# A change to a kernel

A Trainium2 kernel in raw Bass. Each change is traced through the code before it is run; then its result is given, and at the end why.

## The inputs

From the reference program:

~~~python
kernel_name = 'mk_adaln_ffn_d2_seqx_r8_c5d1bc'
~~~

The reference program's inputs, by name, type and shape:

~~~text
x: float32 [64, 32, 512]
cond_128: float32 [64, 128]
fside_S_0: float32 [32]
L0_cond_W0: float32 [128, 128]
L0_cond_b0: float32 [128]
L0_cond_W1: float32 [128, 128]
L0_cond_b1: float32 [128]
L0_cond_W2: float32 [128, 8]
L0_cond_b2: float32 [8]
L0_cond_weight: float32 [8, 32, 32, 1]
L0_cond_bias_k: float32 [8, 32]
L0_ffn_gate_w: float32 [8, 512]
L0_ffn_base_w: float32 [512, 512]
L0_ffn_base_b: float32 [512]
L0_ffn_lora_A: float32 [8, 16, 512]
L0_ffn_lora_B: float32 [8, 512, 16]
L1_cond_weight: float32 [32, 8, 9]
L1_cond_c_weight: float32 [32, 128]
L1_ffn_router_w: float32 [4, 512]
L1_ffn_A: float32 [4, 16, 512]
L1_ffn_B: float32 [4, 512, 16]
~~~

## The kernel

This version passes the check below. Parts that the changes do not touch are left out, as marked.

~~~python
from contextlib import ExitStack
import concourse.bass as bass
from concourse import mybir
F32 = mybir.dt.float32
F32R = mybir.dt.float32r
ALU = mybir.AluOpType
ACT = mybir.ActivationFunctionType
AX_X = mybir.AxisListType.X
P = 128
G = 4
TG = 4
C = 32
BT = P // C
D = 512
DC = D // P
NB = 64
TT = G * TG
TOK = TG * P
K0 = 8
E0 = 8
E1 = 4
R = 16
ER0 = E0 * R
ER1 = E1 * R
LG = ER0 + E0
WX = LG + D
HX = LG + P
PJ = ER1 + E1
QE, QO = 5, 4
NE, NO = QE * PJ, QO * PJ
TAPS = QE + QO
KB = 64 + K0
SCALE0 = 32.0 / 16.0
SCALE1 = 16.0 / 16.0 ** 0.5
A_COND, A_W0, A_W1, A_W2, A_B0, A_B1, A_B2, A_MB, A_N = 0, 64, 192, 320, 328, 329, 330, 338, 466
S_CTX, S_FS, S_BB, S_N = 0, 128, 129, 133
def two_layer_mixer(nc: bass.Bass, xT, early, wrep, lgw, wT, lbT, az, tapw, b1T, side, out):
    with ExitStack() as ctx:
        def sb(name, shape, dt=F32):
            return ctx.enter_context(nc.sbuf_tensor(name, shape, dt))
        def sem(name):
            return ctx.enter_context(nc.semaphore(name))
        ident = sb("ident", [P, P])
        ones = sb("ones", [P, P])
        ones_r = sb("ones_r", [P, P], F32R)
# ... lines 46 to 51 left out
        x1T = sb("x1T", [P, 2, DC, TOK])
        x1_flat = x1T[:, :, :, :].rearrange("p a c n -> p a (c n)")
        wT_s = x1_flat[:, 0, :].rearrange("p (c o) -> p c o", c=DC)
        az_s = x1_flat[:, 1, 0:4 * NE].rearrange("p (m h e) -> p m h e", m=2, h=2)
# ... lines 56 to 61 left out
        ZF_CHUNKS = -(-2 * TAPS * PJ // TOK)
# ... lines 63 to 80 left out
        attT = sb("attT", [K0, NB])
        mixT = sb("mixT", [P, TT, BT, C])
        mixbias = sb("mixbias", [P, TT])
        ctxbias = sb("ctxbias", [P, TT])
        lg_sum = sb("lg_sum", [P, LG])
        pj_sum = sb("pj_sum", [P, PJ])
        row_w = sb("row_w", [P, D], F32R)
        row_b = sb("row_b", [96, TOK], F32R)
        xw_h = sb("xw_h", [P, DC, WX], F32R)
        xw_l = sb("xw_l", [P, DC, WX], F32R)
        base_h, base_l = xw_h[:, :, LG:WX], xw_l[:, :, LG:WX]
        lb_h = sb("lb_h", [P, D], F32R)
        lb_l = sb("lb_l", [P, D], F32R)
        sw_h = sb("sw_h", [P, 2, NE], F32R)
# ... lines 95 to 103 left out
        xT_s = sb("xT_s", [P, 2, DC, TOK])
# ... lines 105 to 107 left out
        lgs, p0 = xp[:, :, 0:LG], xp[:, :, LG:WX]
# ... lines 109 to 114 left out
        xs_flat = xs[:, :, :, :].rearrange("p a h n -> p (a h n)")
# ... lines 116 to 124 left out
        def x_parts(g):
            return (xTh, xTl) if g else (x1Th, x1Tl)
        def x1_parts(i):
            return (x1Th, x1Tl) if i < G - 1 else (xTh, xTl)
        def sum_parts(i):
            return (xsh, xsl) if i < G - 1 else (xw_h[:, 0:2, 0:TOK], xw_l[:, 0:2, 0:TOK])
# ... lines 131 to 134 left out
        def gate_tiles(n, e):
            return dict(top=sb(f"top{n}", [P, TG]),
                        above=above[:, 0:TG * e * 2 * e].rearrange("p (t e s f) -> p t e s f", t=TG, s=2, f=e),
                        eq=eq[:, 0:TG * e * e].rearrange("p (t e f) -> p t e f", t=TG, f=e), rank=sb(f"rank{n}", [P, TG, e]),
                        dif=sb(f"dif{n}", [P, TG, e]), ex=sb(f"ex{n}", [P, TG, e]),
                        kept=sb(f"kept{n}", [P, TG, e]), tot=sb(f"tot{n}", [P, TG]),
                        inv=sb(f"inv{n}", [P, TG]), w=sb(f"w{n}", [P, TG, e]))
        gate0 = gate_tiles(0, E0)
        gate1 = gate_tiles(1, E1)
        ps = ctx.enter_context(nc.psum_tensor("ps", [P, 8, 512], F32))
        Y = (0, 1, 0, 1)
        DLT = (0, 1, 2, 3)
        XLG = (0, 1)
        LGM = (6, 0)
        P0 = (2, 3, 4, 5)
        LWT, PJB, MWT = 6, 7, 7
        RING = (2, 3, 4, 5)
        HID, ATT, LGS, BSUM = 7, 6, 5, 1
        attT_b = ps[0:K0, 6, 0:NB]
        mixb_b = ps[:, 6, 0:NB]
        ctx_b = ps[:, 6, NB:2 * NB]
        attb_b = ps[:, 7, 0:TT * K0]
        psum_b = ps[:, 7, 0:PJ]
        def ring(t, k):
            return RING[(3 * t + "SUV".index(k)) % len(RING)]
        def cols(t):
            return slice(t * P, (t + 1) * P)
        def lg_cols(t):
            return slice(t % 2 * LG, (t % 2 + 1) * LG)
        consts, const_step, place_step, place_ok, warm_ok, zero_ok = (
            sem(n) for n in ("consts", "const_step", "place_step", "place_ok", "warm_ok", "zero_ok"))
        in_early, in_wrep, in_lgw, in_side, in_lb, in_az, in_tap, in_b1 = (
            sem(f"in_{n}") for n in ("early", "wrep", "lgw", "side", "lb", "az", "tap", "b1"))
        in_base = [sem(f"in_base{c}") for c in range(DC)]
        xT_in = [[sem(f"xT_in{a}{c}") for c in range(DC)] for a in range(2)]
# ... lines 170 to 172 left out
        attb_mm, attT_mm, attT_ok, prod_ok, agg_ok, mix_ok, mixb_mm, mixb_ok, obc_ok, obc_hi, obc_lo = (
            sem(n) for n in ("attb_mm", "attT_mm", "attT_ok", "prod_ok", "agg_ok", "mix_ok",
                             "mixb_mm", "mixb_ok", "obc_ok", "obc_hi", "obc_lo"))
        base_hi, base_lo, lb_hi, lb_lo, dif_ok, suv_hi, suv_lo, tap_hi, tap_lo, b1_hi, b1_lo = (
            sem(n) for n in ("base_hi", "base_lo", "lb_hi", "lb_lo", "dif_ok", "suv_hi", "suv_lo",
                             "tap_hi", "tap_lo", "b1_hi", "b1_lo"))
        lgsum_mm, lgsum_ok, bsum_mm, bsum_hi, bsum_lo, ctx_mm, ctx_ok, pjsum_mm, pjsum_ok, pj_ctx_ok = (
            sem(n) for n in ("lgsum_mm", "lgsum_ok", "bsum_mm", "bsum_hi", "bsum_lo", "ctx_mm", "ctx_ok",
                             "pjsum_mm", "pjsum_ok", "pj_ctx_ok"))
        x_hi, x_lo, xl_mm, xl_ok, xa_mm, xa_ok, p0_mm, p0_ok, lg_mm, lg_ok, lgw_hi, lgw_lo = (
            sem(n) for n in ("x_hi", "x_lo", "xl_mm", "xl_ok", "xa_mm", "xa_ok", "p0_mm", "p0_ok", "lg_mm", "lg_ok",
                             "lgw_hi", "lgw_lo"))
        gate0_step, dif0_ok, ex0_ok, lw_ok, lwT_mm, lwT_hi, lwT_lo = (
            sem(n) for n in ("gate0_step", "dif0_ok", "ex0_ok", "lw_ok", "lwT_mm", "lwT_hi", "lwT_lo"))
        y_mm, x1_ok, x1_hi, x1_lo, xs_ok, xs_hi, xs_lo = (
            sem(n) for n in ("y_mm", "x1_ok", "x1_hi", "x1_lo", "xs_ok", "xs_hi", "xs_lo"))
# ... lines 189 to 193 left out
        MIX_STEPS = (1, 2, 4, 6)
        attb = attb_b.rearrange("p (t k) -> p t k", k=K0)
        def mw_half(where, half, a):
            rows = slice(half * ER1, (half + 1) * ER1)
            if where is ps:
                return ps[rows, MWT, 0:TG // 2 * P].rearrange("p (q n) -> p q n", n=P)
            return mwT[rows, :].rearrange("p (q a n) -> p q a n", a=2, n=P)[:, :, a, :]
        def x1_part(i, n):
            hi, lo = x1_parts(i)
            if i < G - 1:
                return x1T[:, i % 2, :, cols(n)], hi[:, :, cols(n)], lo[:, :, cols(n)]
            return x1T[:, i % 2, n, :], hi[:, n, :], lo[:, n, :]
        def sum_part(i, n):
            hi, lo = sum_parts(i)
            if i < G - 1:
                pair = x1T[:, i % 2, :, cols(n)].rearrange("p (h s) n -> p h s n", s=2)
                return pair[:, :, 0, :], pair[:, :, 1, :], xs[:, n % 2, :, :], hi[:, :, cols(n)], lo[:, :, cols(n)]
            return x1T[:, i % 2, 2 * n, :], x1T[:, i % 2, 2 * n + 1, :], xs_last[:, n, :], hi[:, n, :], lo[:, n, :]
# ... lines 212 to 214 left out
            def load_xT(g, c):
                sp.dma_start(xT_s[:, g % 2, c, :], xT[g, :, c, :]).then_inc(xT_in[g % 2][c], 16)
# ... lines 217 to 244 left out
        def _(pool):
            nc.gpsimd.memset(warm[:, :], 0.0).then_inc(warm_ok, 1)
            nc.gpsimd.memset(ident[:, :], 0.0).then_inc(const_step, 1)
            nc.gpsimd.memset(ones_r[:, :].bitcast(F32), 1.0).then_inc(consts, 1)
            pool.wait_ge(const_step, 1)
            nc.gpsimd.affine_select(out=ident[:, :], in_=ident[:, :], compare_op=ALU.not_equal, fill=1.0,
                                    base=0, pattern=[[-1, P]], channel_multiplier=1).then_inc(consts, 1)
            nc.gpsimd.memset(ones[:, :], 1.0).then_inc(consts, 1)
            nc.gpsimd.memset(lower[:, :, :], 1.0).then_inc(const_step, 1)
            pool.wait_ge(const_step, 2)
            nc.gpsimd.affine_select(out=lower[:, :, :], in_=lower[:, :, :], compare_op=ALU.is_gt, fill=0.0,
                                    base=0, pattern=[[1, E0], [-1, E0]], channel_multiplier=0).then_inc(consts, 1)
            nc.gpsimd.memset(mixT[:, :, :, :].rearrange("p t j o -> p (t j o)"), 0.0).then_inc(zero_ok, 1)
            nc.gpsimd.memset(row_b[:, :].bitcast(F32), 0.0).then_inc(zero_ok, 1)
            def bias_rows(g):
                if g == 1:
                    pool.wait_ge(obc_hi, 2)
                    pool.wait_ge(obc_lo, 1)
                elif g:
                    pool.wait_ge(xs_lo, TG * g)
                b0 = g * TG * BT
                nc.gpsimd.tensor_tensor(obc, attT[:, b0:b0 + TG * BT].unsqueeze(2).to_broadcast([K0, TG * BT, C]),
                                        early_s[0:K0, A_MB:A_MB + C].unsqueeze(1).to_broadcast([K0, TG * BT, C]),
                                        ALU.mult).then_inc(obc_ok, 1)
            def context(g):
                nc.gpsimd.tensor_tensor(pj_ctx[:, :, :], pj_sum[:, :].unsqueeze(1).to_broadcast([P, TG, PJ]),
                                        ctxbias[:, TG * g:TG * (g + 1)].unsqueeze(2).to_broadcast([P, TG, PJ]),
                                        ALU.mult).then_inc(pj_ctx_ok, 1)
            def x_low(g, c):
                pool.wait_ge(x_hi, DC * g + c + 1)
                hi, lo = x_parts(g)
                nc.gpsimd.tensor_tensor(lo[:, c, :], xT_s[:, g % 2, c, :], hi[:, c, :].bitcast(F32),
                                        ALU.subtract).then_inc(x_lo, 1)
            def z_low(p, t):
                pool.wait_ge(ze_hi, TG * p + t + 1)
                nc.gpsimd.tensor_tensor(zl[:, t, 0:QE, :].rearrange("p k e -> p (k e)"), zf[:, t % 2, 0:NE],
                                        zh[:, t, 0:QE, :].bitcast(F32).rearrange("p k e -> p (k e)"),
                                        ALU.subtract).then_inc(ze_lo, 1)
                pool.wait_ge(zo_hi, TG * p + t + 1)
                nc.gpsimd.tensor_tensor(zl[:, t, QE:TAPS, :].rearrange("p k e -> p (k e)"), zf[:, t % 2, NE:NE + NO],
                                        zh[:, t, QE:TAPS, :].bitcast(F32).rearrange("p k e -> p (k e)"),
                                        ALU.subtract).then_inc(zo_lo, 1)
            def x1_low(i, n):
                pool.wait_ge(x1_hi, TG * i + n + 1)
                full, hi, lo = x1_part(i, n)
                nc.gpsimd.tensor_tensor(lo, full, hi.bitcast(F32), ALU.subtract).then_inc(x1_lo, 1)
            def shifted_low(n, lo, full, hi):
                pool.wait_ge(suv_hi, n)
                nc.gpsimd.tensor_tensor(lo, full, hi.bitcast(F32), ALU.subtract).then_inc(suv_lo, 1)
# ... lines 294 to 303 left out
            for c in range(DC):
                x_low(1, c)
            pool.wait_ge(dif_ok, 1)
            shifted_low(2, uw_l[:, :, :], ue[:, :, :], uw_h[:, :, :])
            pool.wait_ge(dif_ok, 2)
            shifted_low(3, vw_l[:, :, :], ud, vw_h[:, :, :])
            bias_rows(1)
            pool.wait_ge(tap_hi, 1)
            nc.gpsimd.tensor_tensor(tap_l[:, :, :].rearrange("p k c -> p (k c)"), tapw_s,
                                    tap_h[:, :, :].bitcast(F32).rearrange("p k c -> p (k c)"),
                                    ALU.subtract).then_inc(tap_lo, 1)
            pool.wait_ge(b1_hi, 1)
            nc.gpsimd.tensor_tensor(b1_l[:, :], b1T_s, b1_h[:, :].bitcast(F32), ALU.subtract).then_inc(b1_lo, 1)
            pool.wait_ge(lw_ok, 2)
            for t in range(TG):
                x1_low(0, t)
            pool.wait_ge(ctx_ok, 1)
            pool.wait_ge(pjsum_ok, 1)
            pool.wait_ge(mix_ok, BT * G)
            context(0)
            for i in range(1, G):
                p, n = i - 1, i + 1
                if n < G:
                    for c in range(DC):
                        x_low(n, c)
                    for t in range(TG):
                        z_low(p, t)
                        x1_low(i, t)
                    bias_rows(n)
                else:
                    for c in range(DC):
                        x1_low(i, c)
                    for t in range(TG):
                        z_low(p, t)
                pool.wait_ge(pj_ok, i)
                context(i)
            for t in range(TG - 1):
                z_low(G - 1, t)
        @block.scalar
        def _(act):
# ... lines 344 to 346 left out
            def x_high(g, c):
                act.wait_ge(xT_in[g % 2][c], 16 * (g // 2 + 1))
                if g > 1 and c == 0:
                    act.wait_ge(p0_mm, TG * g)
                nc.scalar.activation(x_parts(g)[0][:, c, :], xT_s[:, g % 2, c, :], ACT.Copy).then_inc(x_hi, 1)
            def xl_out(half):
                act.wait_ge(xl_mm, half + 1)
                nc.scalar.activation(lgs[:, 2 * half:2 * half + 2, :],
                                     ps[:, XLG[half], 0:2 * LG].rearrange("p (t e) -> p t e", e=LG),
                                     ACT.Copy).then_inc(xl_ok, 1)
            def xa_out(g, t):
                act.wait_ge(xa_mm, TG * (g - 1) + t + 1)
                if t == 0:
                    act.wait_ge(lw_ok, g)
                    act.wait_ge(y_mm, DC * (g - 1) + 1)
                nc.scalar.activation(xp[:, t, 0:HX], ps[:, P0[t], 0:HX], ACT.Copy).then_inc(xa_ok, 1)
            def p0_out(g, t):
                act.wait_ge(p0_mm, TG * g + t + 1)
                if g == 0:
                    if t == 0:
                        act.wait_ge(agg_ok, 1)
                    nc.scalar.activation(p0[:, t, :], ps[:, P0[t], :], ACT.Copy).then_inc(p0_ok, 1)
                else:
                    nc.scalar.activation(xp[:, t, HX:WX], ps[:, P0[t], 0:WX - HX], ACT.Copy).then_inc(p0_ok, 1)
            def s_out(p, t):
                act.wait_ge(s_mm, TG * p + t + 1)
                if TG * p + t >= 2:
                    act.wait_ge(zo_ok, TG * p + t - 1)
                nc.scalar.activation(s_sb[:, t % 2, :], ps[:, ring(t, "S"), 0:NE], ACT.Copy).then_inc(s_ok, 1)
            def z_high(p, t):
                act.wait_ge(ze_ok, TG * p + t + 1)
                if p and t == 0:
                    act.wait_ge(pj_mm, p)
                nc.scalar.activation(zh[:, t, 0:QE, :].rearrange("p k e -> p (k e)"), zf[:, t % 2, 0:NE],
                                     ACT.Copy).then_inc(ze_hi, 1)
                act.wait_ge(zo_ok, TG * p + t + 1)
                nc.scalar.activation(zh[:, t, QE:TAPS, :].rearrange("p k e -> p (k e)"), zf[:, t % 2, NE:NE + NO],
                                     ACT.Copy).then_inc(zo_hi, 1)
            def gate_exp(i, g, dif_ok, ex_ok):
                act.wait_ge(dif_ok, i + 1)
                nc.scalar.activation(g["ex"][:, :, :], g["dif"][:, :, :], ACT.Exp).then_inc(ex_ok, 1)
            def lwT_high(i):
                act.wait_ge(lwT_mm, i + 1)
                nc.scalar.activation(lwTh[:, :], ps[:, LWT, :], ACT.Copy).then_inc(lwT_hi, 1)
            def x1_high(i, n):
                if i < G - 1:
                    act.wait_ge(x1_ok, DC * (i + 1))
                    if i:
                        act.wait_ge(v_mm, TG * (i - 1) + n + 1)
                else:
                    act.wait_ge(x1_ok, DC * i + n + 1)
                    act.wait_ge(p0_mm, TG * G)
                full, hi, lo = x1_part(i, n)
                nc.scalar.activation(hi, full, ACT.Copy).then_inc(x1_hi, 1)
            def sums_high(i, n):
                act.wait_ge(xs_ok, TG * i + n + 1)
                even, odd, full, hi, lo = sum_part(i, n)
                nc.scalar.activation(hi, full, ACT.Copy).then_inc(xs_hi, 1)
            def mwT_high(p):
                act.wait_ge(mwT_mm, p + 1)
                for a in range(2):
                    nc.scalar.activation(mw_half(mwT, 0, a), mw_half(ps, a, a), ACT.Copy).then_inc(mwT_hi, 1)
            def bias_high(g):
                act.wait_ge(obc_ok, g + 1)
                if g:
                    act.wait_ge(y_mm, DC * g)
                for r in (0, 64):
                    nc.scalar.activation(row_b[r:r + K0, :], xs_flat[0:K0, :], ACT.Copy).then_inc(obc_hi, 1)
            def mix_place(g):
                act.wait_ge(agg_ok, MIX_STEPS[g])
                for j in range(BT):
                    rows = slice(j * C, (j + 1) * C)
                    nc.scalar.activation(mixT[rows, TG * g:TG * (g + 1), j, :], agg[rows, TG * g:TG * (g + 1), :],
                                         ACT.Copy).then_inc(mix_ok, 1)
            def base_high(c):
                act.wait_ge(in_base[c], 16)
                nc.scalar.activation(base_h[:, c, :], wT_s[:, c, :], ACT.Copy).then_inc(base_hi, 1)
            act.wait_ge(in_early, 16)
            act.wait_ge(h1_mm, 1)
# ... lines 426 to 446 left out
            xl_out(1)
            nc.scalar.activation(xw_h[:, :, 0:LG], lgw_s[:, :, :], ACT.Copy).then_inc(lgw_hi, 1)
            act.wait_ge(zero_ok, 1)
            mix_place(0)
            act.wait_ge(in_az, 16)
            nc.scalar.activation(sw_h[:, :, :], az_s[:, 1, :, :], ACT.Copy).then_inc(suv_hi, 1)
            act.wait_ge(zero_ok, 2)
            bias_high(0)
            act.wait_ge(dif_ok, 1)
            nc.scalar.activation(uw_h[:, :, :], ue[:, :, :], ACT.Copy).then_inc(suv_hi, 1)
            act.wait_ge(in_lb, 16)
            nc.scalar.activation(lb_h[:, :], lbT_s, ACT.Copy).then_inc(lb_hi, 1)
            act.wait_ge(dif_ok, 2)
            nc.scalar.activation(vw_h[:, :, :], ud, ACT.Copy).then_inc(suv_hi, 1)
            gate_exp(0, gate0, dif0_ok, ex0_ok)
            act.wait_ge(bsum_mm, 1)
            nc.scalar.activation(row_w[:, :], ps[:, BSUM, :], ACT.Copy).then_inc(bsum_hi, 1)
            for c in range(DC):
                x_high(1, c)
            act.wait_ge(in_tap, 16)
            nc.scalar.activation(tap_h[:, :, :].rearrange("p k c -> p (k c)"), tapw_s, ACT.Copy).then_inc(tap_hi, 1)
            act.wait_ge(in_b1, 16)
            nc.scalar.activation(b1_h[:, :], b1T_s, ACT.Copy).then_inc(b1_hi, 1)
            lwT_high(0)
            for t in range(TG):
                p0_out(0, t)
            for g in range(1, G):
                mix_place(g)
            for t in range(TG):
                xa_out(1, t)
            bias_high(1)
            act.wait_ge(pjsum_mm, 1)
            nc.scalar.activation(pj_sum[:, :], psum_b, ACT.Copy).then_inc(pjsum_ok, 1)
            for t in range(TG):
                x1_high(0, t)
            gate_exp(1, gate0, dif0_ok, ex0_ok)
            p0_out(1, 0)
            p0_out(1, 1)
            sums_high(0, 0)
            sums_high(0, 1)
            p0_out(1, 2)
            lwT_high(1)
            p0_out(1, 3)
            sums_high(0, 2)
            sums_high(0, 3)
            for i in range(1, G - 1):
                p, n = i - 1, i + 1
                for c in range(DC):
                    x_high(n, c)
                for t in range(TG):
                    s_out(p, t)
                    z_high(p, t)
                    x1_high(i, t)
                sums_high(i, 0)
                sums_high(i, 1)
                xa_out(n, 0)
# ... lines 503 to 542 left out
        def _(dve):
            GATE_STEPS = 7
            def gates(i, g, logits, e, scale, step_sem, dif_ok, ex_ok):
                count = [GATE_STEPS * i]
                def step(ins):
                    count[0] += 1
                    ins.then_inc(step_sem, 1)
                    dve.wait_ge(step_sem, count[0])
# ... lines 551 to 571 left out
            def minus(lo, full, hi):
                return nc.vector.tensor_tensor(lo, full, hi.bitcast(F32), ALU.subtract)
            def mix_sum(step, prod, t0, n):
                nc.vector.tensor_tensor(prod, attb[:, t0:t0 + n, :].unsqueeze(2).to_broadcast([P, n, C, K0]),
                                        wrep_s[:, :, :].unsqueeze(1).to_broadcast([P, n, C, K0]),
                                        ALU.mult).then_inc(prod_ok, 1)
                dve.wait_ge(prod_ok, step)
                nc.vector.reduce_sum(agg[:, t0:t0 + n, :], prod, AX_X).then_inc(agg_ok, 1)
            def mix_half(g, half):
                step = MIX_STEPS[g - 1] + half + 1
                dve.wait_ge(agg_ok, step - 1)
                mix_sum(step, prod_half, TG * g + half * TG // 2, TG // 2)
            def logits(i, t):
                dve.wait_ge(lg_mm, TG * i + 2 * (t // 2) + 2)
                if i == 0:
                    dve.wait_ge(lgsum_ok, 1)
                    dve.wait_ge(mixb_ok, 1)
                nc.vector.scalar_tensor_tensor(out=lgs[:, t, :], in0=lg_sum[:, :], scalar=mixbias[:, TG * i + t:TG * i + t + 1],
                                               in1=ps[:, LGM[t // 2], lg_cols(t)], op0=ALU.mult, op1=ALU.add).then_inc(lg_ok, 1)
            def route0(i):
                dve.wait_ge(lg_ok, TG * (i + 1))
                gates(i, gate0, lgs[:, :, ER0:LG], E0, SCALE0, gate0_step, dif0_ok, ex0_ok)
                if i:
                    dve.wait_ge(lwT_mm, i)
                nc.vector.tensor_tensor(lw[:, :, :].rearrange("p t (e r) -> p t e r", r=R),
                                        lgs[:, :, 0:ER0].rearrange("p t (e r) -> p t e r", r=R),
                                        gate0["w"][:, :, :].unsqueeze(3).to_broadcast([P, TG, E0, R]),
                                        ALU.mult).then_inc(lw_ok, 1)
            def lwT_low(i):
                dve.wait_ge(lwT_hi, i + 1)
                minus(lwTl[:, :], ps[:, LWT, :], lwTh[:, :]).then_inc(lwT_lo, 1)
            def bias_low(g):
                dve.wait_ge(obc_hi, 2 * (g + 1))
                minus(row_b[32:32 + K0, :], xs_flat[0:K0, :], row_b[0:K0, :]).then_inc(obc_lo, 1)
            def make_x1(i, c):
                dve.wait_ge(y_mm, DC * i + c + 1)
                dve.wait_ge(xT_in[i % 2][c], 16 * (i // 2 + 1))
                nc.vector.scalar_tensor_tensor(out=x1T[:, i % 2, c, :], in0=ps[:, Y[c], :],
                                               scalar=side_s[:, S_BB + c:S_BB + c + 1], in1=xT_s[:, i % 2, c, :],
                                               op0=ALU.add, op1=ALU.add).then_inc(x1_ok, 1)
            def z_full(p, t):
                dve.wait_ge(s_ok, TG * p + t + 1)
                dve.wait_ge(u_mm, TG * p + t + 1)
# ... lines 615 to 620 left out
                nc.vector.tensor_tensor(zf[:, t % 2, 0:NE], ps[:, ring(t, "U"), 0:NE], s_sb[:, t % 2, :],
                                        ALU.add).then_inc(ze_ok, 1)
                dve.wait_ge(v_mm, TG * p + t + 1)
                nc.vector.tensor_tensor(zf[:, t % 2, NE:NE + NO], ps[:, ring(t, "V"), 0:NO], s_sb[:, t % 2, 0:NO],
# ... lines 625 to 638 left out
            def mwT_low(p):
                for a in range(2):
                    dve.wait_ge(mwT_hi, 2 * p + a + 1)
                    minus(mw_half(mwT, 1, a), mw_half(ps, a, a), mw_half(mwT, 0, a)).then_inc(mwT_lo, 1)
            def make_out(p, c):
                dve.wait_ge(d_mm, DC * p + c + 1)
                if p:
                    dve.wait_ge(out_done[c], 16 * p)
                nc.vector.tensor_tensor(outb[:, c, :], ps[:, DLT[c], :], x1T[:, p % 2, c, :], ALU.add).then_inc(out_ok, 1)
            def sums(i, n):
                if i < G - 1:
                    dve.wait_ge(x1_ok, DC * (i + 1))
                    if n >= 2:
                        dve.wait_ge(xs_lo, TG * i + n - 1)
                    if n == 0:
                        dve.wait_ge(obc_lo, max(i, 1) + 1)
                else:
                    dve.wait_ge(x1_ok, DC * i + 2 * n + 2)
                even, odd, full, hi, lo = sum_part(i, n)
                nc.vector.tensor_tensor(full, even, odd, ALU.add).then_inc(xs_ok, 1)
            def sums_low(i, n):
                dve.wait_ge(xs_hi, TG * i + n + 1)
                even, odd, full, hi, lo = sum_part(i, n)
                minus(lo, full, hi).then_inc(xs_lo, 1)
            def x_low(c):
                dve.wait_ge(x_hi, c + 1)
                hi, lo = x_parts(0)
                minus(lo[:, c, :], xT_s[:, 0, c, :], hi[:, c, :]).then_inc(x_lo, 1)
            def base_low(c):
                dve.wait_ge(base_hi, c + 1)
                minus(base_l[:, c, :], wT_s[:, c, :], base_h[:, c, :]).then_inc(base_lo, 1)
# ... lines 670 to 700 left out
            for j in range(BT):
                rows = slice(j * C, (j + 1) * C)
                last = nc.vector.tensor_scalar(ctxbias[rows, :], ctx_b[rows, j:NB:BT],
                                               side_s[rows, S_FS:S_FS + 1], None, ALU.add)
            last.then_inc(ctx_ok, 1)
            dve.wait_ge(lgw_hi, 1)
            minus(xw_l[:, :, 0:LG], lgw_s[:, :, :], xw_h[:, :, 0:LG]).then_inc(lgw_lo, 1)
            for t in range(TG):
                logits(0, t)
            dve.wait_ge(consts, 4)
            route0(0)
            bias_low(0)
            dve.wait_ge(lb_hi, 1)
            minus(lb_l[:, :], lbT_s, lb_h[:, :]).then_inc(lb_lo, 1)
            dve.wait_ge(bsum_hi, 1)
            minus(row_w[64:96, :], ps[64:96, BSUM, :], row_w[64:96, :]).then_inc(bsum_lo, 1)
            lwT_low(0)
            dve.wait_ge(base_lo, DC)
            mix_sum(2, prods[1], TG, TG)
            mix_half(2, 0)
            mix_half(2, 1)
            dve.wait_ge(suv_lo, 3)
            make_x1(0, 0)
            mix_half(3, 0)
            make_x1(0, 1)
            mix_half(3, 1)
            make_x1(0, 2)
            make_x1(0, 3)
            dve.wait_ge(agg_ok, MIX_STEPS[G - 1])
            bias_low(1)
            for t in range(TG):
                logits(1, t)
            route0(1)
            sums(0, 0)
            sums(0, 1)
            sums_low(0, 0)
            sums(0, 2)
            sums_low(0, 1)
            sums(0, 3)
            lwT_low(1)
            sums_low(0, 2)
            sums_low(0, 3)
            for i in range(1, G - 1):
                p, n = i - 1, i + 1
                for c in range(DC):
                    make_x1(i, c)
# ... lines 747 to 806 left out
        def _(pe):
            def keep_busy(bank, n):
                for _ in range(n):
                    nc.tensor.matmul(ps[:, bank, 0:2 * P], ones_r[:, :], ones_r[:, :].unsqueeze(1).to_broadcast([P, 2, P]),
                                     start=True, stop=True)
            def hi_lo(dst, stationary, moving, start=True, stop=True):
                n = len(stationary)
                for c in range(n):
                    (sh, sl), (mh, ml) = stationary[c], moving[c]
                    nc.tensor.matmul(dst, sh, mh, start=start and c == 0, stop=False)
                    nc.tensor.matmul(dst, sh, ml, start=False, stop=False)
                    last = nc.tensor.matmul(dst, sl, mh, start=False, stop=stop and c == n - 1)
                return last
            def mixer(i, t):
                return mixT[:, TG * i + t, :, :].rearrange("p j o -> p (j o)")
            def x_logits(half, tiles=(0, 1)):
                pe.wait_ge(in_lgw, 16)
                for t in (2 * half + a for a in tiles):
                    for c in range(DC):
                        pe.wait_ge(xT_in[0][c], 16)
                        last = nc.tensor.matmul(ps[:, XLG[half], lg_cols(t)], xT_s[:, 0, c, cols(t)], lgw_s[:, c, :],
                                                start=c == 0, stop=c == DC - 1)
                if tiles[-1]:
                    last.then_inc(xl_mm, 1)
            def mix_logits(i, t):
                if i == 0:
                    pe.wait_ge(xl_ok, t // 2 + 1)
                else:
                    pe.wait_ge(xa_ok, TG * (i - 1) + t + 1)
                    if t == 0:
                        pe.wait_ge(lwT_lo, i)
                    elif t == 2:
                        pe.wait_ge(x1_ok, DC * (i - 1) + DC - 1)
                pe.wait_ge(mix_ok, BT * (i + 1) if i < 2 else BT * G)
                nc.tensor.matmul(ps[:, LGM[t // 2], lg_cols(t)], mixer(i, t), lgs[:, t, :],
                                 start=True, stop=True).then_inc(lg_mm, 1)
            def x_first(g, t, chunks=range(DC)):
                if chunks[0] == 0:
                    if g == 1:
                        pe.wait_ge(p0_ok, t + 1)
                        pe.wait_ge(lgw_lo, 1)
                    elif t == 0:
                        pe.wait_ge(zo_ok, TG * (g - 1) - 1)
                    elif t == 1:
                        pe.wait_ge(s_ok, TG * (g - 1))
                    elif t == 2:
                        pe.wait_ge(ze_ok, TG * (g - 1))
                    else:
                        pe.wait_ge(zo_ok, TG * (g - 1))
                hi, lo = x_parts(g)
                for c in chunks:
                    pe.wait_ge(x_lo, DC * g + c + 1)
                    last = hi_lo(ps[:, P0[t], 0:HX], [(hi[:, c, cols(t)], lo[:, c, cols(t)])],
                                 [(xw_h[:, c, 0:HX], xw_l[:, c, 0:HX])], start=c == 0, stop=c == DC - 1)
                if chunks[-1] == DC - 1:
                    last.then_inc(xa_mm, 1)
            def x_base(g, t, chunks=range(DC)):
                first = HX if g else LG
                hi, lo = x_parts(g)
                for c in chunks:
                    if g == 0:
                        pe.wait_ge(x_lo, c + 1)
                        pe.wait_ge(base_lo, c + 1)
                    elif c == 0:
                        pe.wait_ge(xa_ok, TG * (g - 1) + t + 1)
                    last = hi_lo(ps[:, P0[t], 0:WX - first], [(hi[:, c, cols(t)], lo[:, c, cols(t)])],
                                 [(xw_h[:, c, first:WX], xw_l[:, c, first:WX])], start=c == 0, stop=c == DC - 1)
                if chunks[-1] == DC - 1:
                    last.then_inc(p0_mm, 1)
            def turn_lw(i):
                pe.wait_ge(lw_ok, i + 1)
                for t in range(TG):
                    last = nc.tensor.transpose(ps[:, LWT, cols(t)], lw[:, t, :], ident[:, :])
                last.then_inc(lwT_mm, 1)
            def mix_base(i, c):
                if c >= 2:
                    pe.wait_ge(x1_ok, DC * i + c - 1)
                elif i < 2:
                    pe.wait_ge(lg_ok, TG * (i + 1))
                    if i == 0:
                        pe.wait_ge(bsum_lo, 1)
                    else:
                        pe.wait_ge(x1_ok, DC * i)
                else:
                    pe.wait_ge(out_ok, DC * (i - 2) + c + 1)
                if c == 0:
                    pe.wait_ge(obc_hi, 2 * (i + 1))
                    pe.wait_ge(obc_lo, i + 1)
                nc.tensor.matmul(ps[:, Y[c], :], row_w[0:KB, cols(c)], row_b[0:KB, :], start=True, stop=False)
                for t in range(TG):
                    pe.wait_ge(p0_ok, TG * i + t + 1)
                    nc.tensor.matmul(ps[:, Y[c], cols(t)], p0[:, t, cols(c)], mixer(i, t), start=False, stop=False)
            def experts0(i, c):
                if c == 0:
                    pe.wait_ge(lwT_lo, i + 1)
                    if i == 0:
                        pe.wait_ge(lb_lo, 1)
                hi_lo(ps[:, Y[c], :], [(lb_h[:, cols(c)], lb_l[:, cols(c)])], [(lwTh[:, :], lwTl[:, :])],
                      start=False).then_inc(y_mm, 1)
            def make_y(i):
                for c in range(DC):
                    mix_base(i, c)
                    experts0(i, c)
            def project(p, t):
                if p < G - 1:
                    pe.wait_ge(x1_lo, TG * p + t + 1)
                    pe.wait_ge(xs_lo, TG * p + t + 1)
                else:
                    pe.wait_ge(x1_lo, TG * p + DC)
                    pe.wait_ge(xs_lo, TG * p + 2)
                (sum_h, sum_l), (x1_h, x1_l) = sum_parts(p), x1_parts(p)
                if p == 0 and t == 0:
                    pe.wait_ge(suv_lo, 3)
                if t == 0 and p == G - 1:
                    pe.wait_ge(zo_ok, TG * p - 1)
                elif t == 2:
                    pe.wait_ge(zo_ok, TG * p + 1)
                elif t == 3:
                    pe.wait_ge(zo_ok, TG * p + 2)
                hi_lo(ps[:, ring(t, "S"), 0:NE], [(sum_h[:, h, cols(t)], sum_l[:, h, cols(t)]) for h in range(2)],
                      [(sw_h[:, h, :], sw_l[:, h, :]) for h in range(2)]).then_inc(s_mm, 1)
                if t == 0 and p == G - 1:
                    pe.wait_ge(s_ok, TG * p)
                elif t:
                    pe.wait_ge(s_ok, TG * p + t)
                hi_lo(ps[:, ring(t, "U"), 0:NE], [(x1_h[:, 2 * h, cols(t)], x1_l[:, 2 * h, cols(t)]) for h in range(2)],
                      [(uw_h[:, h, :], uw_l[:, h, :]) for h in range(2)]).then_inc(u_mm, 1)
                if t == 0 and p == G - 1:
                    pe.wait_ge(ze_ok, TG * p)
                elif t:
                    pe.wait_ge(ze_ok, TG * p + t)
                hi_lo(ps[:, ring(t, "V"), 0:NO],
                      [(x1_h[:, 2 * h + 1, cols(t)], x1_l[:, 2 * h + 1, cols(t)]) for h in range(2)],
                      [(vw_h[:, h, :], vw_l[:, h, :]) for h in range(2)]).then_inc(v_mm, 1)
            def taps(p):
                if p == 0:
                    pe.wait_ge(pjsum_ok, 1)
                else:
                    pe.wait_ge(mwT_lo, 2 * p)
                for ready, odd, ks in ((ze_lo, False, range(QE)), (zo_lo, True, range(QE, TAPS))):
                    if p == G - 1:
                        pe.wait_ge(ready, TG * G - 1)
                        pe.wait_ge(z_last, 2 if odd else 1)
                    else:
                        pe.wait_ge(ready, TG * (p + 1))
                    last = hi_lo(ps[:, PJB, 0:TG * PJ], [(tap_h[:, k, :], tap_l[:, k, :]) for k in ks],
                                 [(zh[:, :, k, :], zl[:, :, k, :]) for k in ks], start=not odd, stop=odd)
                last.then_inc(pj_mm, 1)
            def turn_mw(p):
                pe.wait_ge(mw_ok, p + 1)
                for q in range(TG // 2):
                    last = nc.tensor.transpose(ps[:, MWT, q * P:(q + 1) * P],
                                               mw[:, 2 * q:2 * q + 2, :].rearrange("p a e -> p (a e)"), ident[:, :])
                last.then_inc(mwT_mm, 1)
# ... lines 961 to 1018 left out
            pe.wait_ge(mixb_ok, 1)
            pe.wait_ge(ctx_ok, 1)
            for t in range(TG):
                mix_logits(0, t)
            pe.wait_ge(base_lo, DC)
            for n, part in enumerate((base_h, base_l)):
                for c in range(DC):
                    last = nc.tensor.matmul(ps[:, BSUM, :], ones_r[:, :], part[:, c, :],
                                            start=n + c == 0, stop=n == 1 and c == DC - 1)
            last.then_inc(bsum_mm, 1)
            for c in range(2, DC):
                for t in range(TG):
                    x_base(0, t, (c,))
            turn_lw(0)
            for c in range(DC):
                for t in range(TG):
                    x_first(1, t, (c,))
            make_y(0)
            for t in range(TG):
                mix_logits(1, t)
            pe.wait_ge(in_az, 16)
            pe.wait_ge(prod_ok, MIX_STEPS[G - 1])
            for m in range(2):
                for h in range(2):
                    last = nc.tensor.matmul(psum_b, ones[:, :], az_s[:, m, h, 2 * PJ:3 * PJ],
                                            start=m + h == 0, stop=m + h == 2)
            last.then_inc(pjsum_mm, 1)
            x_base(1, 0)
            x_base(1, 1)
            x_base(1, 2)
            turn_lw(1)
            x_base(1, 3)
            for i in range(1, G - 1):
                p, n = i - 1, i + 1
                make_y(i)
                for t in range(TG):
                    project(p, t)
                x_first(n, 0)
                x_first(n, 1)
                taps(p)
                x_first(n, 2)
                x_first(n, 3)
# ... lines 1061 to 1090 left out
def kernel(**inputs):
# ... lines 1092 to 1096 left out
    def by_chunk(m):
        return m.reshape(*m.shape[:-1], 2, P, 2).swapaxes(-1, -2)
    def rows_by_chunk(m):
        return by_chunk(m.T).reshape(-1, DC, P).transpose(2, 1, 0)
# ... lines 1101 to 1109 left out
    early[0:K0, A_MB:A_MB + P] = _np.tile(a["L0_cond_bias_k"], (1, BT))
    side = _np.zeros((P, S_N), _np.float32)
    side[:, S_CTX:S_CTX + P] = _np.tile(a["L1_cond_c_weight"].T, (1, BT))
    side[:, S_FS] = _np.tile(a["fside_S_0"], BT)
    side[:, S_BB:S_BB + DC] = by_chunk(a["L0_ffn_base_b"]).reshape(DC, P).T
    wrep = _np.tile(a["L0_cond_weight"][..., 0].transpose(2, 1, 0), (BT, 1, 1))
# ... lines 1116 to 1131 left out
    CI = conv.shape[1]
# ... lines 1133 to 1140 left out
    for name, v in (("xT", xT), ("early", early), ("wrep", wrep), ("lgw", lgw), ("wT", wT), ("lbT", lbT),
# ... lines 1142 to 1144 left out
        args.append(nc.dram_tensor(f"in_{name}_dram", v.shape, _mybir.dt.from_np(v.dtype), kind="ExternalInput").ap())
    args.append(nc.dram_tensor("out_0_dram", (G, P, DC, TOK), F32, kind="ExternalOutput").ap())
# ... lines 1147 to 1151 left out
~~~

## The check

Each version is built for the chip and then run in the instruction-level simulator with its race detector on. The run must end, and the outputs must be finite and agree with the reference within bounds. A version can fail by a data race, a semaphore race, a deadlock, NaN or inf, wrong values, a read of memory that it has not written, or a refusal by the build. The simulator fills memory that was never written with NaN and refuses most reads of bytes that still belong to an earlier tile.

## Change 1, to the kernel above

~~~diff
--- before.py
+++ after.py
@@ -29,7 +29,7 @@
 QE, QO = 5, 4
 NE, NO = QE * PJ, QO * PJ
 TAPS = QE + QO
-KB = 64 + K0
+KB = 32 + K0
 SCALE0 = 32.0 / 16.0
 SCALE1 = 16.0 / 16.0 ** 0.5
 A_COND, A_W0, A_W1, A_W2, A_B0, A_B1, A_B2, A_MB, A_N = 0, 64, 192, 320, 328, 329, 330, 338, 466
@@ -84,8 +84,9 @@
         ctxbias = sb("ctxbias", [P, TT])
         lg_sum = sb("lg_sum", [P, LG])
         pj_sum = sb("pj_sum", [P, PJ])
-        row_w = sb("row_w", [P, D], F32R)
-        row_b = sb("row_b", [96, TOK], F32R)
+        row_w = sb("row_w", [1, D])
+        sum_w = sb("sum_w", [P, DC])
+        row_b = sb("row_b", [KB, TOK], F32R)
         xw_h = sb("xw_h", [P, DC, WX], F32R)
         xw_l = sb("xw_l", [P, DC, WX], F32R)
         base_h, base_l = xw_h[:, :, LG:WX], xw_l[:, :, LG:WX]
@@ -149,7 +150,7 @@
         P0 = (2, 3, 4, 5)
         LWT, PJB, MWT = 6, 7, 7
         RING = (2, 3, 4, 5)
-        HID, ATT, LGS, BSUM = 7, 6, 5, 1
+        HID, ATT, LGS, BSUM, WSUM, BROW = 7, 6, 5, 1, 1, 6
         attT_b = ps[0:K0, 6, 0:NB]
         mixb_b = ps[:, 6, 0:NB]
         ctx_b = ps[:, 6, NB:2 * NB]
@@ -176,8 +177,8 @@
         base_hi, base_lo, lb_hi, lb_lo, dif_ok, suv_hi, suv_lo, tap_hi, tap_lo, b1_hi, b1_lo = (
             sem(n) for n in ("base_hi", "base_lo", "lb_hi", "lb_lo", "dif_ok", "suv_hi", "suv_lo",
                              "tap_hi", "tap_lo", "b1_hi", "b1_lo"))
-        lgsum_mm, lgsum_ok, bsum_mm, bsum_hi, bsum_lo, ctx_mm, ctx_ok, pjsum_mm, pjsum_ok, pj_ctx_ok = (
-            sem(n) for n in ("lgsum_mm", "lgsum_ok", "bsum_mm", "bsum_hi", "bsum_lo", "ctx_mm", "ctx_ok",
+        lgsum_mm, lgsum_ok, bsum_mm, bsum_ok, wsum_mm, wsum_ok, brow_mm, xb_ok, ctx_mm, ctx_ok, pjsum_mm, pjsum_ok, pj_ctx_ok = (
+            sem(n) for n in ("lgsum_mm", "lgsum_ok", "bsum_mm", "bsum_ok", "wsum_mm", "wsum_ok", "brow_mm", "xb_ok", "ctx_mm", "ctx_ok",
                              "pjsum_mm", "pjsum_ok", "pj_ctx_ok"))
         x_hi, x_lo, xl_mm, xl_ok, xa_mm, xa_ok, p0_mm, p0_ok, lg_mm, lg_ok, lgw_hi, lgw_lo = (
             sem(n) for n in ("x_hi", "x_lo", "xl_mm", "xl_ok", "xa_mm", "xa_ok", "p0_mm", "p0_ok", "lg_mm", "lg_ok",
@@ -258,7 +259,6 @@
             nc.gpsimd.memset(row_b[:, :].bitcast(F32), 0.0).then_inc(zero_ok, 1)
             def bias_rows(g):
                 if g == 1:
-                    pool.wait_ge(obc_hi, 2)
                     pool.wait_ge(obc_lo, 1)
                 elif g:
                     pool.wait_ge(xs_lo, TG * g)
@@ -317,15 +317,16 @@
             pool.wait_ge(lw_ok, 2)
             for t in range(TG):
                 x1_low(0, t)
-            pool.wait_ge(ctx_ok, 1)
-            pool.wait_ge(pjsum_ok, 1)
-            pool.wait_ge(mix_ok, BT * G)
-            context(0)
             for i in range(1, G):
                 p, n = i - 1, i + 1
                 if n < G:
                     for c in range(DC):
                         x_low(n, c)
+                    if i == 1:
+                        pool.wait_ge(ctx_ok, 1)
+                        pool.wait_ge(pjsum_ok, 1)
+                        pool.wait_ge(mix_ok, BT * G)
+                        context(0)
                     for t in range(TG):
                         z_low(p, t)
                         x1_low(i, t)
@@ -409,9 +410,8 @@
             def bias_high(g):
                 act.wait_ge(obc_ok, g + 1)
                 if g:
-                    act.wait_ge(y_mm, DC * g)
-                for r in (0, 64):
-                    nc.scalar.activation(row_b[r:r + K0, :], xs_flat[0:K0, :], ACT.Copy).then_inc(obc_hi, 1)
+                    act.wait_ge(brow_mm, g)
+                nc.scalar.activation(row_b[0:K0, :], xs_flat[0:K0, :], ACT.Copy).then_inc(obc_hi, 1)
             def mix_place(g):
                 act.wait_ge(agg_ok, MIX_STEPS[g])
                 for j in range(BT):
@@ -460,7 +460,7 @@
             nc.scalar.activation(vw_h[:, :, :], ud, ACT.Copy).then_inc(suv_hi, 1)
             gate_exp(0, gate0, dif0_ok, ex0_ok)
             act.wait_ge(bsum_mm, 1)
-            nc.scalar.activation(row_w[:, :], ps[:, BSUM, :], ACT.Copy).then_inc(bsum_hi, 1)
+            nc.scalar.activation(row_w[:, :], ps[0:1, BSUM, :], ACT.Copy).then_inc(bsum_ok, 1)
             for c in range(DC):
                 x_high(1, c)
             act.wait_ge(in_tap, 16)
@@ -470,29 +470,29 @@
             lwT_high(0)
             for t in range(TG):
                 p0_out(0, t)
-            for g in range(1, G):
-                mix_place(g)
+            mix_place(1)
             for t in range(TG):
                 xa_out(1, t)
             bias_high(1)
-            act.wait_ge(pjsum_mm, 1)
-            nc.scalar.activation(pj_sum[:, :], psum_b, ACT.Copy).then_inc(pjsum_ok, 1)
             for t in range(TG):
                 x1_high(0, t)
             gate_exp(1, gate0, dif0_ok, ex0_ok)
             p0_out(1, 0)
             p0_out(1, 1)
-            sums_high(0, 0)
-            sums_high(0, 1)
             p0_out(1, 2)
             lwT_high(1)
             p0_out(1, 3)
-            sums_high(0, 2)
-            sums_high(0, 3)
+            for t in range(TG):
+                sums_high(0, t)
+            mix_place(2)
+            mix_place(3)
             for i in range(1, G - 1):
                 p, n = i - 1, i + 1
                 for c in range(DC):
                     x_high(n, c)
+                if i == 1:
+                    act.wait_ge(pjsum_mm, 1)
+                    nc.scalar.activation(pj_sum[:, :], psum_b, ACT.Copy).then_inc(pjsum_ok, 1)
                 for t in range(TG):
                     s_out(p, t)
                     z_high(p, t)
@@ -601,11 +601,21 @@
                 dve.wait_ge(lwT_hi, i + 1)
                 minus(lwTl[:, :], ps[:, LWT, :], lwTh[:, :]).then_inc(lwT_lo, 1)
             def bias_low(g):
-                dve.wait_ge(obc_hi, 2 * (g + 1))
+                dve.wait_ge(obc_hi, g + 1)
                 minus(row_b[32:32 + K0, :], xs_flat[0:K0, :], row_b[0:K0, :]).then_inc(obc_lo, 1)
+            def bias_x(i, c):
+                dve.wait_ge(brow_mm, i + 1)
+                dve.wait_ge(xT_in[i % 2][c], 16 * (i // 2 + 1))
+                dve.wait_ge(x_lo, DC * i + c + 1)
+                if i == 0:
+                    dve.wait_ge(xl_mm, 2)
+                    dve.wait_ge(wsum_ok, 1)
+                nc.vector.scalar_tensor_tensor(out=xT_s[:, i % 2, c, :], in0=ps[:, BROW, :], scalar=sum_w[:, c:c + 1],
+                                               in1=xT_s[:, i % 2, c, :], op0=ALU.mult, op1=ALU.add).then_inc(xb_ok, 1)
             def make_x1(i, c):
+                bias_x(i, c)
                 dve.wait_ge(y_mm, DC * i + c + 1)
-                dve.wait_ge(xT_in[i % 2][c], 16 * (i // 2 + 1))
+                dve.wait_ge(xb_ok, DC * i + c + 1)
                 nc.vector.scalar_tensor_tensor(out=x1T[:, i % 2, c, :], in0=ps[:, Y[c], :],
                                                scalar=side_s[:, S_BB + c:S_BB + c + 1], in1=xT_s[:, i % 2, c, :],
                                                op0=ALU.add, op1=ALU.add).then_inc(x1_ok, 1)
@@ -712,32 +722,29 @@
             bias_low(0)
             dve.wait_ge(lb_hi, 1)
             minus(lb_l[:, :], lbT_s, lb_h[:, :]).then_inc(lb_lo, 1)
-            dve.wait_ge(bsum_hi, 1)
-            minus(row_w[64:96, :], ps[64:96, BSUM, :], row_w[64:96, :]).then_inc(bsum_lo, 1)
+            dve.wait_ge(wsum_mm, 1)
+            nc.vector.tensor_copy(sum_w[:, :], ps[:, WSUM, 0:DC]).then_inc(wsum_ok, 1)
             lwT_low(0)
             dve.wait_ge(base_lo, DC)
             mix_sum(2, prods[1], TG, TG)
-            mix_half(2, 0)
-            mix_half(2, 1)
             dve.wait_ge(suv_lo, 3)
-            make_x1(0, 0)
-            mix_half(3, 0)
-            make_x1(0, 1)
-            mix_half(3, 1)
-            make_x1(0, 2)
-            make_x1(0, 3)
-            dve.wait_ge(agg_ok, MIX_STEPS[G - 1])
+            for c in range(DC):
+                make_x1(0, c)
             bias_low(1)
             for t in range(TG):
                 logits(1, t)
             route0(1)
+            for g in (2, 3):
+                for half in range(2):
+                    mix_half(g, half)
+            dve.wait_ge(agg_ok, MIX_STEPS[G - 1])
+            lwT_low(1)
             sums(0, 0)
             sums(0, 1)
             sums_low(0, 0)
             sums(0, 2)
             sums_low(0, 1)
             sums(0, 3)
-            lwT_low(1)
             sums_low(0, 2)
             sums_low(0, 3)
             for i in range(1, G - 1):
@@ -834,7 +841,7 @@
                 else:
                     pe.wait_ge(xa_ok, TG * (i - 1) + t + 1)
                     if t == 0:
-                        pe.wait_ge(lwT_lo, i)
+                        pe.wait_ge(xb_ok, DC * i)
                     elif t == 2:
                         pe.wait_ge(x1_ok, DC * (i - 1) + DC - 1)
                 pe.wait_ge(mix_ok, BT * (i + 1) if i < 2 else BT * G)
@@ -884,18 +891,18 @@
                 elif i < 2:
                     pe.wait_ge(lg_ok, TG * (i + 1))
                     if i == 0:
-                        pe.wait_ge(bsum_lo, 1)
+                        pe.wait_ge(wsum_ok, 1)
                     else:
                         pe.wait_ge(x1_ok, DC * i)
                 else:
                     pe.wait_ge(out_ok, DC * (i - 2) + c + 1)
-                if c == 0:
-                    pe.wait_ge(obc_hi, 2 * (i + 1))
-                    pe.wait_ge(obc_lo, i + 1)
-                nc.tensor.matmul(ps[:, Y[c], :], row_w[0:KB, cols(c)], row_b[0:KB, :], start=True, stop=False)
                 for t in range(TG):
                     pe.wait_ge(p0_ok, TG * i + t + 1)
-                    nc.tensor.matmul(ps[:, Y[c], cols(t)], p0[:, t, cols(c)], mixer(i, t), start=False, stop=False)
+                    nc.tensor.matmul(ps[:, Y[c], cols(t)], p0[:, t, cols(c)], mixer(i, t), start=t == 0, stop=False)
+            def bias_row(i):
+                pe.wait_ge(lwT_lo, i + 1)
+                pe.wait_ge(obc_lo, i + 1)
+                nc.tensor.matmul(ps[:, BROW, :], ones_r[0:KB, :], row_b[:, :], start=True, stop=True).then_inc(brow_mm, 1)
             def experts0(i, c):
                 if c == 0:
                     pe.wait_ge(lwT_lo, i + 1)
@@ -906,6 +913,8 @@
             def make_y(i):
                 for c in range(DC):
                     mix_base(i, c)
+                    if c == 0:
+                        bias_row(i)
                     experts0(i, c)
             def project(p, t):
                 if p < G - 1:
@@ -1029,6 +1038,10 @@
             for c in range(2, DC):
                 for t in range(TG):
                     x_base(0, t, (c,))
+            pe.wait_ge(bsum_ok, 1)
+            for c in range(DC):
+                last = nc.tensor.matmul(ps[:, WSUM, c:c + 1], row_w[0:1, cols(c)], ones[0:1, 0:1], start=True, stop=True)
+            last.then_inc(wsum_mm, 1)
             turn_lw(0)
             for c in range(DC):
                 for t in range(TG):
@@ -1036,13 +1049,6 @@
             make_y(0)
             for t in range(TG):
                 mix_logits(1, t)
-            pe.wait_ge(in_az, 16)
-            pe.wait_ge(prod_ok, MIX_STEPS[G - 1])
-            for m in range(2):
-                for h in range(2):
-                    last = nc.tensor.matmul(psum_b, ones[:, :], az_s[:, m, h, 2 * PJ:3 * PJ],
-                                            start=m + h == 0, stop=m + h == 2)
-            last.then_inc(pjsum_mm, 1)
             x_base(1, 0)
             x_base(1, 1)
             x_base(1, 2)
@@ -1051,6 +1057,14 @@
             for i in range(1, G - 1):
                 p, n = i - 1, i + 1
                 make_y(i)
+                if i == 1:
+                    pe.wait_ge(in_az, 16)
+                    pe.wait_ge(prod_ok, MIX_STEPS[G - 1])
+                    for m in range(2):
+                        for h in range(2):
+                            last = nc.tensor.matmul(psum_b, ones[:, :], az_s[:, m, h, 2 * PJ:3 * PJ],
+                                                    start=m + h == 0, stop=m + h == 2)
+                    last.then_inc(pjsum_mm, 1)
                 for t in range(TG):
                     project(p, t)
                 x_first(n, 0)
~~~

### Trace

1. The diff, in order.
   - KB becomes 40. `row_w` becomes a `[1, D]` F32 tile, `sum_w` `[P, DC]` is new, and `row_b` shrinks to 40 rows.
   - WSUM (bank 1) and BROW (bank 6) are named. Semaphores `bsum_ok`, `wsum_mm`, `wsum_ok`, `brow_mm`, `xb_ok` replace `bsum_hi` and `bsum_lo`.
   - Pool: `bias_rows(1)` drops its `obc_hi` wait, and `context(0)` moves behind `x_low(2, c)`.
   - ACT: `bias_high` writes one copy. The `row_w` copy reads one partition. `mix_place(2)`, `mix_place(3)`, `sums_high(0, 0)`, `sums_high(0, 1)` and the `pj_sum` copy move later.
   - DVE: `bias_x` is added, updating `xT_s` in place. `sum_w` is copied from bank 1. `mix_half` and `lwT_low(1)` move.
   - PE: `mix_logits` waits on `xb_ok`. The bias matmul leaves `mix_base` for `bias_row`. Matmuls into WSUM are added. The `pjsum` block moves from before `x_base(1, 0)` to after `make_y(1)`.

2. New shapes. `row_b` is cleared whole by Pool's memset; rows 0:8 get the high part and rows 32:40 the low part, so 40 rows suffice. `ones_r[0:KB, :]` against `row_b` is F32R on both sides with K=40, and 512 columns fill one bank. WSUM uses F32 `row_w[0:1, cols(c)]` and F32 `ones[0:1, 0:1]`, K=1, giving `[128, 1]`. Summing rows 0:40 gives hi plus lo on every partition; multiplied by `sum_w`, it reproduces the old outer product. These operands look legal.

3. Bank 1. Does WSUM collide with BSUM's read? `pe.wait_ge(bsum_ok, 1)` follows the ACT copy. The four WSUM matmuls each set start; the Trainium skill's PSUM page says this clears bits and not data, so the earlier columns survive. DVE copies after `wsum_mm` 1, and `mix_base(0, 0)` waits `wsum_ok` 1 before Y reaches bank 1. Clear.

4. Bank 6. `bias_row(i)` waits `lwT_lo` i+1, so both ACT's and DVE's reads of LWT are over. `bias_x` waits `brow_mm` i+1. The next writer is `mix_logits(1, 0)`, which waits `xb_ok` 4; all four `bias_x(0, c)` reads are then done. `turn_lw(1)` waits `lw_ok` 2, after the logits were read.

5. In-place `xT_s`. Can `bias_x(0, c)` overwrite something still needed? The readers are the x logits (`xl_mm` 2), ACT's high part and the low part (`x_lo` c+1, itself behind `x_hi`). For i=1, `x_lo` 4+c+1 covers Pool's subtraction. `make_x1` reads after `xb_ok` DC*i+c+1. All covered.

6. Row buffers. `bias_rows(1)` waits `obc_lo` 1; `bias_low(0)` itself waited `obc_hi` 1, so the dropped wait is implied. `bias_high(1)` waits `brow_mm` 1 before rewriting `row_b`, and `bias_low(1)` waits `obc_hi` 2 behind that. Closed.

7. Can the moves deadlock around i=1? ACT's `pj_sum` copy waits `pjsum_mm`, which follows `make_y(1)` on PE. `make_y(1)` needs `p0_ok` 8, `lwT_lo` 2, `obc_lo` 2 and `x1_ok`. ACT gives the p0 copies and `lwT_high(1)` before its loop; DVE reaches `lwT_low(1)` after `mix_half`, which needs only its own counters. `sums_low(0, n)` needs `sums_high(0, n)`, issued after `p0_out(1, 3)`. Pool runs `x_low(2, c)` before its `pjsum_ok` wait, and `bias_x(1, c)` needs only `x_lo` up to 8, from `x_low(1, c)`. `prod_ok` 6 comes from `mix_half(3, 1)`, before `make_x1(1, 0)`. No cycle shows.

8. The moved `pjsum` block: bank 7. `attb_b` shares that bank, and `prod_ok` 6 ends its readers. `taps(0)` waits `pjsum_ok` 1. The destination is safe. The source remains: `az_s[:, m, h, 2 * PJ:3 * PJ]`. Where do those bytes live?

9. `az_s = x1_flat[:, 1, 0:4 * NE]` lies in `x1T[:, 1]`. PJ = 64+4 = 68 and NE = 340. The four reads cover flat columns 136:204, 476:544, 816:884 and 1156:1224. Chunks of `x1T[:, 1, c, :]` are 512 columns wide, so the reads hit chunk 0, chunks 0 and 1, chunk 1, and chunk 2.

10. Who writes those chunks? `make_x1(1, c)` writes `out=x1T[:, i % 2, c, :]` with i=1, after `y_mm` 4+c+1. Before the change, `pjsum` stood ahead of `make_y(1)` on PE. The TensorE page states that matmuls complete in program order, so `y_mm` 5 implied that the `az_s` reads were over. After the change, `y_mm` 5 to 8 are all raised ahead of `pjsum`, and that order is gone.

11. The run by hand at i=1.
    - `experts0(1, 0)` raises `y_mm` to 5; DVE may write chunk 0.
    - `mix_base(1, 2)` waits `x1_ok` DC*1+2-1 = 5, so chunk 0 has been overwritten.
    - `mix_base(1, 3)` waits `x1_ok` 6, so chunk 1 has been overwritten.
    - `experts0(1, 2)` raises `y_mm` to 7, which frees `make_x1(1, 2)` to write columns 1024:1536. PE goes on to `experts0(1, 3)`, then `pjsum`, which reads 1156:1224.

12. Does any wait order `make_x1(1, 2)` (`x1_ok` 7) against that read? `pjsum` waits `in_az` 16 and `prod_ok` 6, both met earlier. The last `x1_ok` wait on PE before it is 6. On DVE, `make_x1(1, 2)` and its `bias_x` wait `brow_mm`, `xT_in`, `x_lo`, `y_mm` and `xb_ok`; none is raised by `pjsum`. The DVE write and the PE read are therefore unordered on the same SBUF bytes.

13. Values as well: chunks 0 and 1 already hold x1 of group 1 on every schedule, so `pj_sum` would be a sum of activations in place of weights, and `context(g)` would carry it into the outputs. These two overwrites are ordered, so on their own they would give finite wrong values.

14. Left out: z_full, gates and kernel in part, and route1 and experts1 whole. None of them can order the PE read against `make_x1(1, 2)`, since both waits are printed.

15. Weighing. The new bank, row and in-place accesses are each closed by a printed wait. The moved `pjsum` block reads a weight overlay in `x1T[:, 1]` after its new owner has begun to fill it. The unordered pair at chunk 2 is present on every schedule and should be reported during the run; the wrong `pj_sum` would surface only when outputs are compared. The forecast is a data race, with wrong values as the runner-up.

Verdict before the run: it fails with a data race (chance of passing: 3 in 100).

### Result

The version failed with a data race.

~~~text
RaceCondition: Single-core race (core 0)
WRITE(x1T) without proper synchronization with prior op READ(x1T) which is PE instruction #284, but this WRITE is only synchronized with PE instructions through #273.
Prior Instruction I-1820 :  PE Matmult out=[dt.float32@ps_set+3584:[[4096, 128], [1, 68]]] in=[dt.float32@x1T_set+3204:[[4096, 128], [1, 68]], dt.float32@ones_set:[[128, 128], [1, 128]]] start_tensor_calc=False stop_tensor_calc=True tile_size=(128, 128) tile_position=(0, 0)  update:S[pjsum_mm]++1
Current Instruction I-911 : DVE TensorScalarPtr wait:S[xb_ok]>=7 out=[dt.float32@x1T_set+3072:[[4096, 128], [1, 512]]] in=[dt.float32@ps_set:[[4096, 128], [1, 512]], dt.float32@side_s_set+131:[[133, 128], [1, 1]], dt.float32@xT_s_set+3072:[[4096, 128], [1, 512]]] op0=AluOpType.add reverse0=False op1=AluOpType.add reverse1=False apply_transpose=False is_tensor_scalar_addr=False is_scalar_tensor_tensor=True is_tensor_tensor_scan=False negate_second_output=False  update:S[x1_ok]++1
~~~

## Trying a fix

Steps 9 to 12 found this. I-1820 is the last `pjsum` matmul, reading `x1T` columns 1156:1224 through `az_s`; I-911 is `make_x1(1, 2)`, synchronized with PE only through #273, short of #284. `pjsum` must precede `make_y(1)`, so that `y_mm` 5 to 8 cover its four reads.

~~~diff
--- before.py
+++ after.py
@@ -1057,5 +1057,4 @@
             for i in range(1, G - 1):
                 p, n = i - 1, i + 1
-                make_y(i)
                 if i == 1:
                     pe.wait_ge(in_az, 16)
@@ -1066,4 +1065,5 @@
                                                     start=m + h == 0, stop=m + h == 2)
                     last.then_inc(pjsum_mm, 1)
+                make_y(i)
                 for t in range(TG):
                     project(p, t)
~~~

Every `make_x1(1, c)` waits `y_mm` 5 or more, now raised after `pjsum`, so the weights are read before any overwrite. The added risk is a deadlock on `prod_ok` 6 ahead of `make_y(1)`. DVE reaches it after `route0(1)`, whose PE inputs are already issued and whose exp needs nothing from `make_y(1)`, so none shows. A later fault in left-out lines, or precision of the new bias path, could still surface; a pass is likely. Chance of passing: 87 in 100.

The patched version passed the check.

The pass confirms that the race is gone and that `prod_ok` 6 ahead of `make_y(1)` does not deadlock; the patched version was not run on a chip. The patch cures the fault. It gives up only the placing of `pjsum` behind `make_y(1)`, and `mix_base(1, 0)` now waits for `mix_half(3, 1)`. "`pjsum` must precede `make_y(1)`" is too strict: a place just before `experts0(1, 0)`, which raises `y_mm` 5, would also order the reads.

## Why change 1 failed

The deciding rule is in the Trainium skill's architecture overview: engines run in parallel and synchronize only through semaphores. Before the change, PE's program order put the reads ahead of every `y_mm` increment that `make_x1(1, c)` waits for, so those waits covered them without a semaphore of their own.

A second fault stood behind the race. A wait orders two accesses but does not keep the old bytes: `mix_base(1, 2)` and `mix_base(1, 3)` wait `x1_ok` 5 and 6, so the first three slices were overwritten, in order, before `pjsum` read them. On a chip this second fault would put activations in place of weights every time, and the race could do the same to the last slice (not run). The patched version lacks the second fault as well, since `pjsum` now precedes those waits.

The trace in hindsight. The forecast was right. Steps 9 to 12 decided it and hold: the overlay's columns, and `x1_ok` reaching only 6 on PE before the block. The run settles the unordered pair. It stopped before any output comparison that would show the wrong `pj_sum` of step 13, though the printed waits support that step. The pass of the patched version agrees with step 7 in finding no deadlock, for an order that step 7 did not trace. Step 7's words that `bias_x(1, c)` "needs only" `x_lo` hold for what Pool raises; it also waits `brow_mm` 2 and `xT_in`, as step 12 lists, and `bias_row(1)` raises `brow_mm` 2 once `lwT_lo` 2 and `obc_lo` 2 are met. No deciding step rested on left-out lines.

To carry over. When a block is moved later on its queue, find which overlaid tile its operands live in, and check that the wait of that tile's next writer is still met only after the block, not by increments now issued ahead of it.
